# A change to a kernel

A Trainium2 kernel in Tile. Each change is traced through the code before it is run; then its result is given, and at the end why.

## The inputs

The reference program's inputs, by name, type and shape:

~~~text
L0_attn_x: float32 [8, 512, 128]
L0_attn_wq: float32 [128, 128]
L0_attn_bq: float32 [128]
L0_attn_wk: float32 [128, 128]
L0_attn_bk: float32 [128]
L0_attn_wv: float32 [128, 128]
L0_attn_bv: float32 [128]
L0_attn_wc: float32 [128, 128]
L0_attn_bc: float32 [128]
L0_ffn_router_w: float32 [8, 128]
L0_ffn_router_b: float32 [8]
L0_ffn_experts_inter: float32 [7, 128, 512]
L0_ffn_experts_out: float32 [7, 512, 128]
L1_attn_Wq: float32 [128, 128]
L1_attn_bq: float32 [128]
L1_attn_Wk: float32 [128, 128]
L1_attn_bk: float32 [128]
L1_attn_Wv: float32 [128, 128]
L1_attn_bv: float32 [128]
L1_attn_Wo: float32 [128, 128]
L1_attn_bo: float32 [128]
L1_ffn_signatures_raw: float32 [64, 128]
L1_ffn_knot_values: float32 [8]
L1_ffn_temperature: float32 [1]
L1_ffn_compress_w1: float32 [128, 32]
L1_ffn_compress_b1: float32 [32]
L1_ffn_compress_w2: float32 [32, 2]
L1_ffn_compress_b2: float32 [2]
L1_ffn_spline_w1: float32 [64, 2, 16]
L1_ffn_spline_b1: float32 [64, 16]
L1_ffn_spline_w2: float32 [64, 16, 1]
L1_ffn_spline_b2: float32 [64, 1]
L1_ffn_directions: float32 [64, 128]
L1_ffn_norm_gamma: float32 [128]
L1_ffn_norm_beta: float32 [128]
L1_ffn_output_scale: float32 [1]
L2_attn_Wq: float32 [128, 1024]
L2_attn_Wk: float32 [128, 1024]
L2_attn_Wv: float32 [128, 1024]
L2_attn_Wo: float32 [1024, 128]
L2_attn_bo: float32 [128]
L2_ffn_W: float32 [32, 128, 128]
L2_ffn_b: float32 [32, 128]
L2_ffn_ids: int32 [8]
L2_ffn_weights: float32 [8]
L3_attn_Wq: float32 [128, 128]
L3_attn_bq: float32 [128]
L3_attn_Wk: float32 [128, 128]
L3_attn_bk: float32 [128]
L3_attn_Wv: float32 [128, 128]
L3_attn_bv: float32 [128]
L3_ffn_gate_w: float32 [8, 128]
L3_ffn_w_up: float32 [8, 128, 512]
L3_ffn_w_down: float32 [8, 512, 128]
~~~

## The kernel

This version passes the check below. Parts that the changes do not touch are left out, as marked.

~~~python
from contextlib import ExitStack
import numpy as np
import concourse.bass as bass
import concourse.tile as tile
from concourse import mybir
F32 = mybir.dt.float32
I32 = mybir.dt.int32
AF = mybir.ActivationFunctionType
ALU = mybir.AluOpType
AX = mybir.AxisListType
PSUM = bass.MemoryType.PSUM
DRAM = bass.MemoryType.DRAM
P = 128
NB = 8
NT = 32
EPS = 1e-5
BIG = 3.0e38
CAP = 512
ROWS_Y = 2 * NB * 512
# ... lines 20 to 26 stand in the diff
ROWS = ["l0_bc", "l1_bv", "l1_bo", "gamma", "beta", "l2_bo", "l3_bv"]
COLS = {"l0_bq": (0, 1), "l0_bk": (1, 2), "l1_q": (2, 3), "l1_qs": (3, 4), "l1_k": (4, 5), "l1_ks": (5, 6),
        "l3_q": (6, 7), "l3_k": (7, 8), "l0_bv": (8, 9)}
CONST = {}
def _consts():
    p = np.arange(P, dtype=np.float32)
    parts = {
        "ident": np.eye(P, dtype=np.float32),
        "before": (p[:, None] < p[None, :]).astype(np.float32),
        "ones": np.ones((P, P), np.float32),
        "rev": np.tile(8.0 - np.arange(8, dtype=np.float32), (P, 1)),
        "part": p[:, None],
# ... lines 39 to 45 left out
    parts["summary"] = np.tile(np.where(seg[:, None] == seg[None, :], 0.0, -1e30).astype(np.float32), (4, 1))
# ... lines 47 to 49 left out
    at, arrays = 0, []
    for name, a in parts.items():
        CONST[name] = (at, at + a.shape[1])
        at += a.shape[1]
        arrays.append(a.astype(np.float32))
    return np.ascontiguousarray(np.concatenate(arrays, 1))
def _rope():
# ... lines 57 to 62 left out
    scale = np.float32(SEG_SCALE)
    return np.ascontiguousarray(np.stack([c * scale, s * scale, c, s], 1))
CONSTS = _consts()
ROPE = _rope()
def bc(ap, axis, n):
    a = ap.unsqueeze(axis)
    shape = list(a.shape)
    shape[axis] = n
    return a.to_broadcast(shape)
class Net:
    def __init__(self, ctx, tc, a, x_in, out):
        self.tc, self.nc, self.a, self.x_in, self.out = tc, tc.nc, a, x_in, out
        nc = self.nc
        keep = ctx.enter_context(tc.tile_pool(name="keep", bufs=1))
        self.keep = keep
        dram = ctx.enter_context(tc.tile_pool(name="dram", bufs=1, space=DRAM))
        self.x = [keep.tile([P, 4, P], F32, tag=f"x{b}", name=f"x{b}") for b in range(NB)]
        for b in range(NB):
            nc.sync.dma_start(out=self.x[b], in_=x_in[b].rearrange("(i p) d -> p i d", p=P))
        self.cst = keep.tile([P, CONSTS.shape[1]], F32, tag="cst", name="cst")
        nc.scalar.dma_start(out=self.cst, in_=a["consts"])
        self.rows = keep.tile([P, len(ROWS), P], F32, tag="rows", name="rows")
        nc.scalar.dma_start(out=self.rows, in_=a["rows"].partition_broadcast(P))
        self.cols = keep.tile([P, 9], F32, tag="cols", name="cols")
        nc.scalar.dma_start(out=self.cols, in_=a["cols"])
        self.ident = self.const("ident")
        self.half = keep.tile([P, 8], F32, tag="half", name="half")
        nc.gpsimd.memset(self.half, -0.5)
# ... lines 91 to 94 left out
    def distances(self):
        nc = self.nc
        self.dist = self.keep.tile([P, 512], F32, tag="dist", name="dist")
        nc.gpsimd.iota(self.dist, pattern=[[1, 512]], base=-384, channel_multiplier=-1, allow_small_or_imprecise_dtypes=True)
        self.ahead = self.keep.tile([P, 512], F32, tag="ahead", name="ahead")
# ... lines 100 to 102 left out
    def early(self, pool):
        self.xn = [pool.tile([P, 4, P], F32, tag=f"xn{b}", name=f"xn{b}") for b in range(NB)]
        self.xt = [pool.tile([P, 512], F32, tag=f"xt{b}", name=f"xt{b}") for b in range(NB)]
    def const(self, name):
        lo, hi = CONST[name]
        return self.cst[:, lo:hi]
# ... lines 109 to 113 left out
    def measure(self, srcs, bias=False):
# ... lines 115 to 127 left out
        pool.tensor_tensor(r0, ve, self.half[:, 0:n], ALU.pow)
# ... lines 129 to 138 left out
        return sm, rs
    def whiten(self, b, out=None, src=None):
        src = self.x[b] if src is None else src
        sm, rs = self.measure([src])
        xn = self.act.tile([P, 4, P], F32, tag="xn", name="xn") if out is None else out
# ... lines 144 to 165 stand in the diff
        for i in range(4):
            nc.tensor.transpose(pt[:, i * P : (i + 1) * P], xn[:, i, :], self.ident)
        xt = self.act.tile([P, 512], F32, tag="xt", name="xt") if out is None else out
        nc.scalar.copy(xt, pt)
        return xt
    def longer(self):
        return self.front.tile([P, 512], F32, tag="xta", name="xta")
    def plan(self, todo, at, *steps):
        box = [None]
        def call(step):
            box[0] = step(box[0])
        for n, step in zip(at, steps):
            todo.setdefault(n, []).append(lambda step=step: call(step))
    def l2_ffn_steps(self, b, w, bank, xn=None, xt=None):
        nc = self.nc
        def update(xt):
# ... lines 182 to 184 left out
            nc.gpsimd.tensor_tensor(self.x[b], self.x[b], bc(w["b"], 1, 4), ALU.add)
            flat = "p i d -> p (i d)"
            nc.vector.scalar_tensor_tensor(self.x[b].rearrange(flat), op.rearrange(flat), 0.5, self.x[b].rearrange(flat), ALU.mult, ALU.add)
        return [lambda _: self.whiten(b, xn), lambda xn: self.turned(xn, bank, xt), update]
    def l3_ffn_steps(self, b, w, bank, done=None):
        nc, small = self.nc, self.brief
        gw, wall = w
        box = {}
# ... lines 193 to 198 left out
        def choose(got):
            xt, pr = got
            return xt, box["steps"][1](pr)
        def choose_next(got):
            xt, found = got
            _, o1, o2 = box["steps"][2](found)
# ... lines 205 to 208 left out
        def apply(got, i, h):
            xt, sel = got
# ... lines 211 to 217 left out
            return got
        experts = [lambda got, i=i, h=h: apply(got, i, h) for i in range(4) for h in range(2)]
        return [lambda _: self.whiten(b), lambda xn: self.turned(xn, bank), route, choose, choose_next] + experts
    def first_max(self, pool, v, n, tag, oh=None):
# ... lines 222 to 225 left out
        nc.vector.tensor_tensor(r, v, bc(m, 2, 8), ALU.is_equal)
        nc.vector.tensor_tensor(r, r, bc(self.const("rev"), 1, n), ALU.mult)
# ... lines 228 to 230 left out
        nc.vector.tensor_tensor(oh, r, bc(f, 2, 8), ALU.is_equal)
        return oh
    def top2_steps(self, pool, lp, n, bias, tag, to=(None, None, None)):
        nc = self.nc
        def powers(_):
# ... lines 236 to 238 left out
            else:
                nc.vector.tensor_tensor(lg, lp, bc(bias, 1, n), ALU.add)
            m = pool.tile([P, n], F32, tag=tag + "lm", name="lm")
            nc.vector.tensor_reduce(m, lg, AX.X, ALU.max)
            nc.vector.tensor_tensor(lg, lg, bc(m, 2, 8), ALU.subtract)
            pr = pool.tile([P, n, 8], F32, tag=tag + "pr", name="pr") if to[0] is None else to[0]
            nc.scalar.activation(pr, lg, AF.Exp)
            return pr
        def largest(pr):
# ... lines 248 to 250 left out
            nc.vector.tensor_tensor(pr, pr, bc(s, 2, 8), ALU.mult)
            return pr, self.first_max(pool, pr, n, tag + "t1", to[1])
        def next_largest(got):
            pr, o1 = got
            p2 = pool.tile([P, n, 8], F32, tag=tag + "p2", name="p2")
            nc.vector.scalar_tensor_tensor(p2, o1, -2.0, pr, ALU.mult, ALU.add)
            return pr, o1, self.first_max(pool, p2, n, tag + "t2", to[2])
        return [powers, largest, next_largest]
    def l0_weights(self, pool):
# ... lines 260 to 270 left out
        w["w1"] = pool.tile([P, 7, 512], F32, tag="w1", name="w1")
        w["w2"] = pool.tile([P, 7, 4, P], F32, tag="w2", name="w2")
        for e in range(7):
            nc.sync.dma_start(out=w["w1"][:, e, :], in_=a["l0_w1"][e])
            nc.sync.dma_start(out=w["w2"][:, e], in_=a["l0_w2"][e].rearrange("(c p) h -> p c h", p=P))
# ... lines 276 to 280 left out
    def run(self, todo):
        for n in sorted(todo):
            for work in todo[n]:
                work()
    def returned(self, wk, yd, bufs):
        got = {}
        def load(b):
            for n in range(2):
                r = got[b, n] = wk.tile([P, 4, P], F32, tag=f"back{n}", name="r", bufs=bufs)
                lo = 512 * NB * n + 512 * b
                self.nc.sync.dma_start(out=r, in_=yd[lo : lo + 512, :].rearrange("(i p) d -> p i d", p=P))
        def both(b):
            self.nc.gpsimd.tensor_tensor(got[b, 0], got[b, 0], got[b, 1], ALU.add)
        def add(b):
            self.nc.vector.tensor_tensor(self.x[b], self.x[b], got[b, 0], ALU.add)
        return load, both, add
    def l0_block(self, w):
        nc, tc, a = self.nc, self.tc, self.a
        ALL = {*FIXED, mybir.EngineType.Pool}
        box = {}
        with ExitStack() as c:
            pool = c.enter_context(tc.tile_pool(name="f0", bufs=1))
            acc = c.enter_context(tc.tile_pool(name="f0r", bufs=1, space=PSUM))
            def at(todo, n, work, *args):
                todo.setdefault(n, []).append(lambda: work(*args))
            def banks(ps):
                return lambda name, shape=(P, 512): ps.tile(list(shape), F32, tag="mm", name=name)
            def routed(todo, g, n, wk, bank):
                r = {}
                def logits(k):
                    b = 2 * g + k
                    nc.sync.dma_start(out=self.xd[512 * b : 512 * b + 512, 0:P].rearrange("(i p) d -> p i d", p=P), in_=self.xn[b])
# ... lines 313 to 316 left out
                def begin():
                    r["steps"] = self.top2_steps(pool, r["lp"], 8, w["rb"], "h")
                    r["got"] = r["steps"][0](None)
                def largest():
                    r["got"] = r["steps"][1](r["got"])
                def finish():
                    pr, o1, o2 = r["steps"][2](r["got"])
# ... lines 324 to 327 left out
                    mask = r["mask"] = pool.tile([P, 8, 8], F32, tag="mask", name="mask")
                    nc.vector.tensor_tensor(mask, o1, o2, ALU.add)
                    r["o2"] = o2
                    if g == 0:
                        box["pw"] = pool.tile([P, NT, 8], F32, tag="pw", name="pw")
                        box["past"] = None
                    pw = box["pw"][:, 8 * g : 8 * g + 8, :]
                    nc.vector.scalar_tensor_tensor(pw, pr, 0.5, mask, ALU.mult, ALU.mult)
# ... lines 336 to 350 stand in the diff
                        if g:
                            nc.vector.tensor_tensor(sums, sums, box["past"], ALU.add)
                        box["past"] = sums
                def digits():
                    val, rank, ok, hi, lo, on = (pool.tile([P, 8, 8], F32, tag=t, name=t) for t in ("val", "rank", "ok", "hi", "lo", "on"))
                    nc.vector.tensor_copy(rank, r["rk"])
                    nc.vector.scalar_tensor_tensor(
                        val, r["o2"], float(NT * P), bc(self.const("token")[:, 8 * g : 8 * g + 8], 2, 8), ALU.mult, ALU.add)
                    nc.vector.scalar_tensor_tensor(ok, rank, float(CAP), r["mask"], ALU.is_lt, ALU.mult)
# ... lines 360 to 364 left out
                def tabulate(half):
                    ts = slice(4 * half, 4 * half + 4)
                    if g == half == 0:
                        box["tb"] = acc.tile([112, 224], F32, tag="tb", name="tb")
                    ha = wk.tile([P, 4, 7, 16], F32, tag="ha", name="ha", bufs=2)
                    nc.vector.tensor_tensor(ha, bc(r["hi"][:, ts, 0:7], 3, 16), bc(bc(self.const("high"), 1, 4), 2, 7), ALU.is_equal)
                    (nc.vector if g == 3 else nc.gpsimd).tensor_tensor(ha, ha, bc(r["val"][:, ts, 0:7], 3, 16), ALU.mult)
                    lb = wk.tile([P, 4, 7, 32], F32, tag="lb", name="lb", bufs=2)
                    nc.vector.tensor_tensor(lb, bc(r["lo"][:, ts, 0:7], 3, 32), bc(bc(self.const("low"), 1, 4), 2, 7), ALU.is_equal)
                    return ha, lb
                def enter(half, made):
                    ha, lb = made
                    for t in range(4):
                        nc.tensor.matmul(
                            box["tb"], lhsT=ha[:, t].rearrange("p e a -> p (e a)"), rhs=lb[:, t].rearrange("p e b -> p (e b)"),
# ... lines 380 to 393 stand in the diff
                v = pool.tile([P, 7, 4], F32, tag="v", name="v")
                for e in range(7):
                    nc.sync.dma_start(out=v[:, e, :], in_=tab[16 * e : 16 * e + 16, 32 * e : 32 * e + 32].rearrange("a (b s) -> a b s", s=4))
                second = pool.tile([P, 7, 4], F32, tag="second", name="second")
                nc.vector.tensor_scalar(second, v, NT * P + 0.5, -float(NT * P), ALU.is_gt, ALU.mult)
# ... lines 399 to 403 left out
                nc.vector.scalar_tensor_tensor(free, v, 0.5, self.const("spare").rearrange("p (e s) -> p e s", s=4), ALU.is_lt, ALU.mult)
                dst = box["dst"] = pool.tile([P, 7, 4], I32, tag="dst", name="dst")
                nc.vector.scalar_tensor_tensor(dst, v, -1.0, free, ALU.add, ALU.add)
            def self_part(b):
                for i in range(4):
                    t, x = 4 * b + i, self.x[b][:, i, :]
                    nc.vector.scalar_tensor_tensor(x, self.xn[b][:, i, :], box["pw"][:, t, 7:8], x, ALU.mult, ALU.add)
            def experts(wk, ps, n, beside):
# ... lines 412 to 422 left out
                def turn(e):
                    gp = ps.tile([P, 512], F32, tag="mm", name="gp")
                    for s in range(4):
                        nc.tensor.transpose(gp[:, s * P : (s + 1) * P], gs[e][:, s, 0:P], self.ident)
                    gts[e] = wk.tile([P, 512], F32, tag="gt", name="gt")
                    nc.vector.tensor_copy(gts[e], gp)
                def inner(e):
                    h = hs[e] = wk.tile([P, 4, 512], F32, tag="h", name="h")
                    for ic in range(4):
                        hp = ps.tile([P, 512], F32, tag="hp", name="hp")
                        nc.tensor.matmul(hp, lhsT=w["w1"][:, e, ic * P : (ic + 1) * P], rhs=gts[e], start=True, stop=True)
# ... lines 434 to 437 left out
                def outer(e):
                    op = ps.tile([P, 4, P], F32, tag="mm", name="op")
                    for s in range(4):
                        for ic in range(4):
                            nc.tensor.matmul(op[:, s, :], lhsT=hs[e][:, ic, s * P : (s + 1) * P], rhs=w["w2"][:, e, ic, :], start=(ic == 0), stop=(ic == 3))
                    y = ys[e] = wk.tile([P, 4, P], F32, tag="y", name="y", bufs=3)
                    for s in range(4):
                        nc.scalar.activation(y[:, s, :], op[:, s, :], AF.Copy, scale=gs[e][:, s, P + e : P + e + 1])
# ... lines 446 to 448 left out
                turn(0)
                for e in range(7):
                    inner(e)
                    if e < 6:
                        turn(e + 1)
# ... lines 454 to 458 left out
                    for k, work in enumerate(beside):
                        if k * 7 // len(beside) == e:
                            work()
            def attention(todo, g, n, wk, bank):
                wa = w["a"]
                qk, vs, soft = {}, {}, {}
                def project(k, m):
                    b = 2 * g + k
                    if k == m == 0:
# ... lines 468 to 473 stand in the diff
                def values(k):
                    b = 2 * g + k
                    nc.gpsimd.tensor_copy(soft["firsts"][:, 2, 16 * k : 16 * k + 16], self.xt[b][:, ::32])
# ... lines 477 to 482 stand in the diff
                    sc = bank("sc", (P, 4, 32))
                    for i in range(4):
                        for j in range(4):
# ... lines 486 to 491 stand in the diff
                    nc.vector.tensor_tensor(s, sc, bc(m, 2, 32), ALU.subtract)
                def powers(k):
                    nc.scalar.activation(soft[k], soft[k], AF.Exp, scale=SEG_SCALE if k < 2 else 1.0)
                def divide(k):
                    s, p, n = soft[k], (P, P, 32)[k], (4, 4, 1)[k]
# ... lines 497 to 499 left out
                    nc.vector.tensor_tensor(s, s, bc(r, 2, 32), ALU.mult)
# ... lines 501 to 508 left out
                def summary():
# ... lines 510 to 515 left out
                    nc.vector.scalar_tensor_tensor(s[:, 0, :], vp[:, 1, 0:32], SEG_SCALE, self.const("summary")[0:32], ALU.mult, ALU.add)
                    m = wk.tile([32, 1], F32, tag="m1", name="m")
                    nc.vector.tensor_reduce(m, s, AX.X, ALU.max)
                    nc.vector.tensor_tensor(s, s, bc(m, 2, 32), ALU.subtract)
                def spread():
                    gp = bank("gp", (32, P))
                    nc.tensor.matmul(gp, lhsT=soft[2], rhs=vs[2], start=True, stop=True)
# ... lines 523 to 546 stand in the diff
                box["wvc"] = pool.tile([P, P], F32, tag="wvc", name="wvc")
                nc.scalar.copy(box["wvc"], vc)
                wb = pool.tile([P, P], F32, tag="wb", name="wb")
                nc.vector.tensor_scalar(wb, self.const("ones"), self.col("l0_bv"), 2.0, ALU.mult, ALU.mult)
                bp = bank("bp", (P, P))
# ... lines 552 to 554 left out
            def places():
                own = box["own"] = pool.tile([P, 1024], F32, tag="own", name="own")
                nc.gpsimd.memset(own, 0.0)
                nc.gpsimd.tensor_copy(own[0:32].rearrange("s (t q) -> s t q", q=32), bc(self.ident[0:32, 0:32], 2, 32))
                nc.gpsimd.memset(own[32:33], 1.0)
                for name, n, shape in (("go", 2, [P, P]), ("diag", 4, [P, 4, P])):
                    box[name] = [pool.tile(shape, F32, tag=f"{name}{k}", name=name) for k in range(n)]
                    for t in box[name]:
                        nc.gpsimd.memset(t, 0.0)
            ordered = tc.manual_schedule
# ... lines 565 to 572 stand in the diff
                fold(bank)
                w1 = self.l1_ffn_weights(self.keep)
            with tc.tile_pool(name="f0w", bufs=2) as wk, tc.tile_pool(name="f0e", bufs=2, space=PSUM) as ps, ordered(engines=FIXED):
                experts(wk, ps, 0, [lambda b=b: self_part(b) for b in range(NB)])
            with tc.tile_pool(name="f0m", bufs=2) as wk, tc.tile_pool(name="f0c", bufs=7, space=PSUM) as ps, ordered(engines=ALL):
# ... lines 578 to 594 stand in the diff
                w2, more = box["w2"]
                w3, steps = self.l3_ffn_weights(self.keep, wk, ps)
                parts = [lambda b=b: self_part(b) for b in range(NB)]
                experts(wk, ps, 1, [work for works in zip(parts, steps, more(ps)) for work in works] + [more(ps)[8]])
        return w1, w2, w3
    def apart(self, group, ins):
        self.tc.declare_no_dep(ins, group=group, reason="rows apart")
        self.tc.add_to_no_dep_group(group, ins)
# ... lines 603 to 623 stand in the diff
        w = {}
        def load(name, shape, src, eng=nc.sync):
            w[name] = pool.tile(shape, F32, tag="w_" + name, name=name)
            eng.dma_start(out=w[name], in_=src)
            return w[name]
        raw = load("raw", [P, 64], a["l1_sig"])
        kn = load("kn", [P, 8], a["l1_knots"].partition_broadcast(P))
        tm = load("tm", [P, 1], a["l1_temp"].partition_broadcast(P))
        load("os", [P, 1], a["l1_oscale"].partition_broadcast(P))
        load("cw1", [P, 32], a["l1_cw1"])
        load("cb1", [32, 1], a["l1_cb1"])
        load("cw2", [32, 2], a["l1_cw2"])
        load("cb2", [P, 2], a["l1_cb2"].partition_broadcast(P))
# ... lines 637 to 669 left out
        w["comp"] = [pool.tile([P, 4, 2], F32, tag=f"w_comp{b}", name="comp") for b in range(NB)]
        return w
    def l1_ffn_front(self, b, w, bank, room):
        nc = self.nc
        def squeeze(xt):
            hp = bank("hp", (32, 512))
            nc.tensor.matmul(hp, lhsT=w["cw1"], rhs=xt, start=True, stop=True)
            ht = room("ht", (512,))[0:32, :]
            nc.scalar.activation(ht, hp, AF.Gelu, bias=w["cb1"])
            return ht
        def finish(ht):
            cp = bank("cp", (P, 4, 2))
            for i in range(4):
                nc.tensor.matmul(cp[:, i, :], lhsT=ht[:, i * P : (i + 1) * P], rhs=w["cw2"], start=True, stop=True)
            for n in range(2):
                nc.scalar.activation(w["comp"][b][:, :, n], cp[:, :, n], AF.Tanh, bias=w["cb2"][:, n : n + 1])
        return [squeeze, finish]
    def l1_ffn_steps(self, b, w, bank, room, xn, xt):
        nc, box = self.nc, {}
# ... lines 689 to 694 left out
        def powers(s):
            e = box["e"] = room("e", (4, 8))
            nc.scalar.activation(e, s, AF.Exp, scale=w["nrt"])
# ... lines 698 to 706 left out
        def lookup():
            eq, pr = room("eq", (32, 7)), room("pr", (32, 2, 7))
            v.tensor_tensor(eq, bc(box["y"], 2, 7), bc(self.const("knots"), 1, 32), ALU.is_equal)
            v.tensor_tensor(pr, bc(eq, 2, 2), bc(w["tab"], 1, 32), ALU.mult)
# ... lines 711 to 718 left out
        def first(name):
            g, m, f, r = box["g"], room("m", (4,)), room("fm", (4,)), room("r", (4, 8))
            o = box[name] = room(name, (4, 8))
            v.tensor_reduce(m, g, AX.X, ALU.max)
            v.tensor_tensor(r, g, bc(m, 2, 8), ALU.is_equal)
            v.tensor_tensor(r, r, bc(self.const("rev"), 1, 4), ALU.mult)
            v.tensor_reduce(f, r, AX.X, ALU.max)
            v.tensor_tensor(o, r, bc(f, 2, 8), ALU.is_equal)
        def pick():
            sp = scores(1, 8, 72)
            sel, sg = room("sel", (4, 8, 8)), room("sg", (4, 8))
            v.tensor_tensor(sel, sp.rearrange("p i (c l) -> p i c l", l=8), bc(box["oc"], 3, 8), ALU.mult)
            v.tensor_reduce(sg, sel.rearrange("p i c l -> p i l c"), AX.X, ALU.add)
            box["sg"] = sg
        def outer():
            first("ol")
            sel = box["sel"] = room("sel", (4, 8, 8))
            v.tensor_tensor(sel, bc(box["oc"], 3, 8), bc(box["ol"], 2, 8), ALU.mult)
        def turn():
            tp = bank("tp", (P, 2, P))
            for n in range(2):
                nc.tensor.transpose(tp[:, n, :], box["sel"][:, 2 * n : 2 * n + 2].rearrange("p i c l -> p (i c l)"), self.ident)
            ot = box["ot"] = room("ot", (2, P))
            nc.scalar.copy(ot, tp)
# ... lines 743 to 747 left out
        def spline():
            pa, c = table(0, 65), w["comp"][b]
            hh, h2, mg = room("hh", (4, 16)), room("h2", (4, 16)), room("mg", (4,))
            v.tensor_tensor(hh, pa[:, :, 0:16], bc(c[:, :, 0], 2, 16), ALU.mult)
            v.tensor_tensor(h2, pa[:, :, 16:32], bc(c[:, :, 1], 2, 16), ALU.mult)
# ... lines 753 to 759 left out
        def direct():
            pa = table(65, NPAR)
            z = box["z"] = room("z", (4, P))
            for i in range(4):
                v.scalar_tensor_tensor(z[:, i, :], pa[:, i, :], box["mg"][:, i : i + 1], xn[:, i, :], ALU.mult, ALU.add)
            nc.gpsimd.tensor_tensor(self.x[b], self.x[b], bc(w["gh"][:, 1, :], 1, 4), ALU.add)
        def update():
            z = box["z"]
            v.tensor_tensor(z, z, bc(w["gh"][:, 0, :], 1, 4), ALU.mult)
            v.tensor_tensor(self.x[b], self.x[b], z, ALU.add)
        steps = [lambda: powers(scores(0, 0, 8)), places, lookup, gates, lambda: first("oc"), pick, lambda: powers(box["sg"]), places, lookup,
                 gates, outer, turn, spline, direct, lambda: self.whiten(b, box["z"], box["z"]), update]
        return [lambda _, step=step: step() for step in steps]
    def l1_block(self, w, w2, room, pool_w):
        nc, tc, a = self.nc, self.tc, self.a
        LAG = 11
# ... lines 776 to 780 left out
        with ExitStack() as c:
# ... lines 782 to 786 left out
            for n in range(2):
                q = pool.tile([P, 4, 512], F32, tag=f"q{n}", name="q")
                nc.gpsimd.memset(q, 0.0)
                qs.append(q)
# ... lines 791 to 794 left out
                ks.append(k)
                va = pool.tile([P, 4, 16, 32], F32, tag=f"va{n}", name="va")
                nc.gpsimd.memset(va, 1.0)
                vas.append(va)
                s = dram.tile([9, 16, 512], F32, tag=f"sq{n}", name="sq", bufs=1)
                nc.sync.dma_start(out=s[8], in_=a["zero"].rearrange("(h n) -> h n", n=512))
                scrs.append(s)
# ... lines 802 to 804 left out
            def bank(name, shape=(P, 512)):
                return ps.tile(list(shape), F32, tag="s2", name=name, bufs=4)
            def after(n, work, *args):
                later.setdefault(n, []).append((work, args))
            def project(b, m, bank):
                names = (("l1_q", "l1_qs"), ("l1_k", "l1_ks"))[m]
                t = []
                for r in range(2):
                    pp = bank("pp")
                    nc.tensor.matmul(pp, lhsT=wp[:, 2 * m + r, :], rhs=self.xt[b], start=True, stop=True)
                    u = pool.tile([P, 512], F32, tag=f"rt{r}", name="rt")
                    nc.vector.scalar_tensor_tensor(u, pp, self.col(names[r]), rope[:, 2 * m + r, :], ALU.add, ALU.mult)
                    t.append(u)
# ... lines 818 to 822 left out
                to = (qs, ks)[m][b % 2]
                for j in range(4):
                    nc.sync.dma_start(out=to[32 * j : 32 * j + rows], in_=s[0:rows, 4 * j : 4 * j + 4, :])
            def values(b, bank):
# ... lines 827 to 829 left out
                nc.vector.tensor_tensor(vas[b % 2][:, :, :, 0:8], vp.rearrange("p i (h d) -> p i h d", d=8), bc(bv, 1, 4), ALU.add)
            def first(b, g, i, h):
                q, k = qs[b % 2], ks[b % 2]
                s = ps.tile([P, 2, 512], F32, tag="s1", name="s1", bufs=2)
                for jj in range(2):
                    cut = slice(32 * (2 * h + jj), 32 * (2 * h + jj) + 32)
                    nc.tensor.matmul(s[:, jj, :], lhsT=q[cut, g, i * P : (i + 1) * P], rhs=k[cut, g, :], start=True, stop=True)
                nc.vector.tensor_reduce(nms[b, g // 2][:, i, 2 * h : 2 * h + 2, g % 2], s, AX.X, ALU.max, negate=True)
            def maxima(b, half):
                nm = nms.pop((b, half))
                ct = bank("ct", (8, 512))
                for t in range(4):
                    nc.tensor.transpose(ct[:, t * P : (t + 1) * P], nm[:, t].rearrange("p j g -> p (j g)"), self.ident)
                cs = wk.tile([8, 512], F32, tag="cs", name="cs", bufs=1)
                nc.scalar.copy(cs, ct)
                sm = dram.tile([8, 512], F32, tag="sm", name="sm")
                nc.sync.dma_start(out=sm, in_=cs)
                nc.sync.dma_start(out=qs[b % 2][8::32, 2 * half : 2 * half + 2, :], in_=sm.rearrange("(j g) n -> j g n", g=2))
# ... lines 848 to 856 left out
            def weigh(n, b, g):
# ... lines 858 to 863 left out
                nc.scalar.copy(os, o)
                after(n + 1, turn, n + 1, b, g, os)
            def turn(n, b, g, os):
                at = ats[b]
                tp = bank("tp", (P, 4, 4, 32))
                for i in range(4):
                    nc.tensor.transpose(tp[:, i].rearrange("p j r -> p (j r)"), os[:, i * P : (i + 1) * P], self.ident)
                rc = wk.tile([P, 4, 4], F32, tag="rc", name="rc")
                nc.vector.reciprocal(rc, tp[:, :, :, 8])
                nc.vector.tensor_tensor(
                    at[:, :, 32 * g : 32 * g + 32].rearrange("p i (j d) -> p i j d", d=8), tp[:, :, :, 0:8], bc(rc, 3, 8), ALU.mult)
                if g == 3:
                    after(n + 1, back, n + 1, b)
# ... lines 877 to 883 left out
            def leave(b, tt):
# ... lines 885 to 889 left out
            with tc.tile_pool(name="f0t", bufs=1) as wt, tc.tile_pool(name="f0d", bufs=7, space=PSUM) as pt, tc.manual_schedule(engines=FIXED):
# ... lines 891 to 893 left out
            ps = c.enter_context(tc.tile_pool(name="anp", bufs=1, space=PSUM))
            units = [(b, g, i) for b in range(NB) for g in range(4) for i in range(4)]
            for b in range(NB):
                n = 32 * b
                enter = [lambda _, b=b: self.whiten(b, self.xn[b]), lambda xn, b=b: self.turned(xn, bank, self.xt[b]),
                         lambda _, b=b: project(b, 0, bank), lambda _, b=b: project(b, 1, bank), lambda _, b=b: values(b, bank)]
# ... lines 900 to 903 left out
            for b in range(2):
                n = 32 * (NB + b) - 50
                self.plan(todo, (n - 10, n - 5, n - 3, n - 1), lambda _, b=b: self.whiten(b, self.xn[b]),
                          lambda xn, b=b: self.turned(xn, bank, self.xt[b]), *self.l1_ffn_front(b, w, bank, room))
# ... lines 908 to 915 left out
            with tc.manual_schedule(engines={mybir.EngineType.PE, mybir.EngineType.Activation, mybir.EngineType.DVE}):
                for n in range(len(units) + LAG + 5):
                    one = units[n] if 0 <= n < len(units) else None
                    two = units[n - LAG] if LAG <= n < len(units) + LAG else None
                    if one and one[1] % 2 == 0 and one[2] == 0:
                        nms[one[0], one[1] // 2] = wk.tile([P, 4, 4, 2], F32, tag="nm", name="nm")
                    if two and two[1:] == (0, 0):
                        ats[two[0]] = wk.tile([P, 4, P], F32, tag="at", name="at")
# ... lines 924 to 937 left out
    def l3_block(self, w2, w3, out):
        nc, tc, l3 = self.nc, self.tc, self.l3
        with ExitStack() as c:
            pool = c.enter_context(tc.tile_pool(name="an", bufs=1))
            wk = c.enter_context(tc.tile_pool(name="anw", bufs=2))
            ps = c.enter_context(tc.tile_pool(name="anp", bufs=1, space=PSUM))
            l3.room(pool)
            qs, ks, vas = l3.qs, l3.ks, l3.vas
            def bank(name, shape=(P, 512)):
                return ps.tile(list(shape), F32, tag="tp", name=name, bufs=3)
            scores, maxima, rcs, probs, expos, outs, ats = {}, {}, {}, {}, {}, {}, {}
            def score(n, h):
# ... lines 950 to 975 left out
            def turn(n, h):
                banks = []
                for j in (2 * h, 2 * h + 1):
                    tp = bank("tp", (P, 4, P))
                    for kt in range(4):
                        nc.tensor.transpose(tp[:, kt, :], probs[n][j][:, kt * P : (kt + 1) * P], self.ident)
                    banks.append(tp)
                return banks
# ... lines 984 to 993 left out
                        ats[b] = wk.tile([P, 4, P], F32, tag="at", name="at")
# ... lines 995 to 1020 left out
            def also(n, work, *args):
# ... lines 1022 to 1034 left out
            with tc.manual_schedule(engines={mybir.EngineType.PE, mybir.EngineType.Activation, mybir.EngineType.DVE}):
                for n in range(last + 20):
                    here, prev, two = 0 <= n < last, 0 <= n - 1 < last, 0 <= n - 2 < last
# ... lines 1038 to 1065 left out
    def l2_ffn_weights(self, pool, wk):
        nc, a = self.nc, self.a
        w = {}
        ids = wk.tile([P, 8], I32, tag="ids", name="ids")
        nc.scalar.dma_start(out=ids, in_=a["l2_ids"].partition_broadcast(P))
        idc = wk.tile([8, 1], I32, tag="idc", name="idc")
        nc.scalar.dma_start(out=idc, in_=a["l2_ids"].rearrange("(k o) -> k o", o=1))
        wt = wk.tile([P, 8], F32, tag="wt", name="wt")
        nc.scalar.dma_start(out=wt, in_=a["l2_wts"].partition_broadcast(P))
        wc = wk.tile([8, 1], F32, tag="wc", name="wc")
        nc.scalar.dma_start(out=wc, in_=a["l2_wts"].rearrange("(k o) -> k o", o=1))
        fi = wk.tile([P, 8], F32, tag="fids", name="fi")
        nc.vector.tensor_copy(fi, ids)
        nc.vector.tensor_scalar(fi, fi, float(P), self.const("part"), ALU.mult, ALU.add)
        at = wk.tile([P, 8], I32, tag="at", name="at")
        nc.vector.tensor_copy(at, fi)
        gs = []
        for n in range(8):
            g = wk.tile([P, P], F32, tag=f"g{n}", name="g")
            nc.gpsimd.indirect_dma_start(
                out=g, out_offset=None, in_=a["l2_w"], in_offset=bass.IndirectOffsetOnAxis(ap=at[:, n : n + 1], axis=0))
            gs.append(g)
        gb = wk.tile([8, P], F32, tag="gb", name="gb")
        nc.gpsimd.indirect_dma_start(
            out=gb, out_offset=None, in_=a["l2_b"], in_offset=bass.IndirectOffsetOnAxis(ap=idc, axis=0))
        w["w"] = pool.tile([P, P], F32, tag="we", name="we")
        w["b"] = pool.tile([P, P], F32, tag="bh", name="bh")
        def more(ps):
            def add(n):
                if n == 0:
                    nc.vector.tensor_scalar(w["w"], gs[0], wt[:, 0:1], None, ALU.mult)
                else:
                    nc.vector.scalar_tensor_tensor(w["w"], gs[n], wt[:, n : n + 1], w["w"], ALU.mult, ALU.add)
            def bias():
                wb = wk.tile([8, P], F32, tag="wb8", name="wb")
                nc.vector.tensor_scalar(wb, self.const("ones")[0:8, :], wc, None, ALU.mult)
                bp = ps.tile([P, P], F32, tag="f3", name="bp", bufs=1)
                nc.tensor.matmul(bp, lhsT=wb, rhs=gb, start=True, stop=True)
                nc.vector.tensor_scalar(w["b"], bp, 0.5, None, ALU.mult)
            return [lambda n=n: add(n) for n in range(8)] + [bias]
        return w, more
    def l2_block(self, pool_w, w1, w2, w3, xt0):
# ... lines 1108 to 1114 left out
        with ExitStack() as c:
            pool = c.enter_context(tc.tile_pool(name="a2", bufs=1))
            wk = c.enter_context(tc.tile_pool(name="a2w", bufs=2))
            ps = c.enter_context(tc.tile_pool(name="a2p", bufs=1, space=PSUM))
            bias = pool.tile([P, 16, 512], F32, tag="bias", name="bias")
            def bank(name, shape=(P, 512)):
                return ps.tile(list(shape), F32, tag="mm", name=name, bufs=4)
            qs, ks, vs, es, mins, sums, rbs, turned, atts = {}, {}, {}, {}, {}, {}, {}, {}, {}
            def project(n):
                b, at = n // 8, n % 8 * P
                outs = []
                for made, m in ((qs, 0), (ks, 1)):
                    pp = bank("pp")
# ... lines 1128 to 1131 left out
            def values(n):
# ... lines 1133 to 1141 left out
            def score(n, i):
# ... lines 1143 to 1167 left out
            def turn(n, m):
                if m == 4:
                    blocks = [(jj, i, 2) for jj in range(2) for i in (2, 3)]
                else:
                    blocks = [(m // 2, i, 1) for i in (1, 2, 3)] + [(m // 2, 3, 3)] if m % 2 else [(m // 2, i, 0) for i in range(4)]
                if n not in turned:
                    turned[n] = wk.tile([P, 5, 512], F32, tag="pt", name="pt")
                tp = bank("tp", (P, 4, P))
                for k, (jj, i, kt) in enumerate(blocks):
                    nc.tensor.transpose(tp[:, k, :], block(n, jj, i, kt), self.ident)
                to = turned[n][:, m, :].rearrange("p (k q) -> p k q", q=P)
                return lambda: nc.scalar.copy(to, tp)
# ... lines 1180 to 1205 left out
            def leave(b):
# ... lines 1207 to 1220 left out
            for b in range(NB):
# ... lines 1222 to 1225 left out
                if b >= 2:
                    xn, xt = l3.lend("xn", (4, P)), l3.lend("xt", (512,))
                    self.plan(todo, (n - 23, n - 20, n - 19, n - 18), lambda _, b=b, xn=xn: self.whiten(b, xn),
                              lambda xn, xt=xt: self.turned(xn, bank, xt), *self.l1_ffn_front(b, w1, bank, l3.lend))
# ... lines 1230 to 1244 left out
            with tc.manual_schedule(engines={mybir.EngineType.PE, mybir.EngineType.Activation, mybir.EngineType.DVE}):
                for n in range(-4, last + 4):
                    here, prev, two = 0 <= n < last, 1 <= n <= last, 2 <= n <= last + 1
# ... lines 1248 to 1276 left out
    def l3_ffn_weights(self, pool, wk, ps):
# ... lines 1278 to 1281 left out
        got = {}
        def load(e):
# ... lines 1284 to 1286 left out
        def multiply(e):
            if e + 2 < 8:
                load(e + 2)
            pp = ps.tile([P, P], F32, tag="f3", name="pp", bufs=1)
# ... lines 1291 to 1296 left out
class L3Front:
# ... lines 1298 to 1301 left out
        self.wk = ctx.enter_context(tc.tile_pool(name="l3w", bufs=1))
# ... lines 1303 to 1337 left out
    def project(self, b, m, xt, bank):
        net, nc = self.net, self.net.nc
        pp = bank("pp")
        nc.tensor.matmul(pp, lhsT=self.wp[:, m, :], rhs=xt, start=True, stop=True)
        u = self.wk.tile([P, 512], F32, tag="pu", name="pu")
        nc.scalar.activation(u, pp, AF.Identity, bias=net.col("l3_k") if m else self.bq, scale=1.0 if m else SEG_SCALE)
        s = self.dram.tile([8, 16, 512], F32, tag="sk", name="sk")
        nc.sync.dma_start(out=s.rearrange("d h n -> (d h) n"), in_=u)
        to = (self.qs, self.ks)[m][b % 2]
# ... lines 1347 to 1349 left out
    def values(self, b, xt, bank):
# ... lines 1351 to 1355 left out
def program(tc, a, x_in, out):
    with ExitStack() as ctx:
        net = Net(ctx, tc, a, x_in, out)
        with tc.tile_pool(name="early", bufs=1) as early:
            net.early(early)
            with tc.tile_pool(name="w0", bufs=1) as pw:
                w1, w2, w3 = net.l0_block(net.l0_weights(pw))
            with tc.tile_pool(name="room", bufs=1) as rp, tc.tile_pool(name="w1", bufs=1) as pw:
# ... lines 1364 to 1366 left out
        net.act = ctx.enter_context(tc.tile_pool(name="act", bufs=2))
        net.l3 = L3Front(net, ctx)
        with tc.tile_pool(name="w2", bufs=1) as pw:
            net.l2_block(pw, w1, w2, w3, xt0)
        net.l3_block(w2, w3, out)
def _packed(w, swap):
    w = np.asarray(w)
    heads = w.reshape(w.shape[0], 4, 4, 8)
    if swap:
        heads = np.concatenate([heads[..., 4:], heads[..., :4]], -1)
# ... lines 1377 to 1426 left out
~~~

## The check

Each version is built for the chip and then run in the instruction-level simulator with its race detector on. The run must end, and the outputs must be finite and agree with the reference within bounds. A version can fail by a data race, a semaphore race, a deadlock, NaN or inf, wrong values, a read of memory that it has not written, or a refusal by the build. The simulator fills memory that was never written with NaN and refuses most reads of bytes that still belong to an earlier tile. Tile gives a tile its slot at its first write; tiles of one tag take their slots in the order in which the code first writes them, while other ready work may be reordered; a deadlock over slots is found when the kernel is built.

## Change 1, to the kernel above

~~~diff
--- before.py
+++ after.py
@@ -20,7 +20,7 @@
 ROUND = 12582912.0
 SEG_SCALE = float(np.float32(1.0) / np.sqrt(np.float32(8.0)))
 NPAR = 193
-PAIR, GAP = 8, 6
+PACE = 24
 L1F_PLACES = (0, 2, 4, 6, 8, 10, 11, 13, 15, 17, 19, 20, 22, 24, 26, 31)
 FIXED = {mybir.EngineType.PE, mybir.EngineType.Activation, mybir.EngineType.DVE}
 L1F_TAIL = (0, 1, 2, 3, 4, 5, 6, 7, 8, 9, 10, 11, 12, 13, 14, 17)
@@ -144,22 +144,27 @@
         for i in range(4):
             self.nc.gpsimd.tensor_scalar(xn[:, i, :], src[:, i, :], sm[:, i : i + 1], rs[:, i : i + 1], ALU.subtract, ALU.mult)
         return xn
-    def pair(self, todo, g, n, bank, gap, *also):
+    def pair(self, todo, g, n, bank):
         nc, got = self.nc, []
         def scale(k):
             (nb, rs), b = got[0], 2 * g + k
             for i in range(4):
                 t = 4 * k + i
                 nc.scalar.activation(self.xn[b][:, i, :], self.x[b][:, i, :], AF.Identity, bias=nb[:, t : t + 1], scale=rs[:, t : t + 1])
-        def at(n, work):
-            todo.setdefault(n, []).append(work)
+        def turn(k):
+            pt = bank("pt")
+            for i in range(4):
+                nc.tensor.transpose(pt[:, i * P : (i + 1) * P], self.xn[2 * g + k][:, i, :], self.ident)
+            got.append(pt)
+        def keep(k):
+            nc.scalar.copy(self.xt[2 * g + k], got[1 + k])
+        def at(n, work, *args):
+            todo.setdefault(n, []).append(lambda: work(*args))
         at(n, lambda: got.append(self.measure([self.x[2 * g], self.x[2 * g + 1]], True)))
         for k in range(2):
-            b = 2 * g + k
-            at(n + gap + 2 * k, lambda k=k: scale(k))
-            at(n + gap + 3 + 2 * k, lambda b=b: self.turned(self.xn[b], bank, self.xt[b]))
-            for delay, work in also:
-                at(n + gap + 3 + 2 * k + delay, lambda b=b, work=work: work(b))
+            at(n + 6.5 + 2 * k, scale, k)
+            at(n + 8.6 + 2 * k, turn, k)
+            at(n + 10.5 + 0.7 * k, keep, k)
     def turned(self, xn, bank, out=None):
         nc = self.nc
         pt = bank("pt")
@@ -336,15 +341,22 @@
                     nc.sync.dma_start(out=self.xd[1024 * g : 1024 * g + 1024, P : P + 8].rearrange("(i p) e -> p i e", p=P), in_=pw)
                 def ranks():
                     mask = r["mask"]
+                    part = pool.tile([P, 2, 2, 8], F32, tag="part", name="part")
+                    quad = pool.tile([P, 8], F32, tag="quad", name="quad")
+                    pairs = mask.rearrange("p (a b c) e -> p a b c e", a=2, b=2)
+                    nc.vector.tensor_tensor(part, pairs[:, :, :, 0, :], pairs[:, :, :, 1, :], ALU.add)
+                    nc.vector.tensor_tensor(quad, part[:, 0, 0, :], part[:, 0, 1, :], ALU.add)
                     rk = r["rk"] = bank("rk", (P, 8, 8))
+                    to = rk.rearrange("p (a b c) e -> p a b c e", a=2, b=2)
+                    ones = self.const("ones")
                     nc.tensor.matmul(
                         rk.rearrange("p i e -> p (i e)"), lhsT=self.const("before"), rhs=mask.rearrange("p i e -> p (i e)"),
                         start=True, stop=False, skip_group_check=True)
                     if g:
-                        nc.tensor.matmul(rk, lhsT=self.const("ones"), rhs=bc(box["past"], 1, 8), start=False, stop=False, skip_group_check=True)
-                    for t in range(7):
-                        nc.tensor.matmul(
-                            rk[:, t + 1 : 8, :], lhsT=self.const("ones"), rhs=bc(mask[:, t, :], 1, 7 - t), start=False, stop=(t == 6), skip_group_check=True)
+                        nc.tensor.matmul(rk, lhsT=ones, rhs=bc(box["past"], 1, 8), start=False, stop=False, skip_group_check=True)
+                    nc.tensor.matmul(rk[:, 1::2, :], lhsT=ones, rhs=mask[:, 0::2, :], start=False, stop=False, skip_group_check=True)
+                    nc.tensor.matmul(to[:, :, 1, :, :], lhsT=ones, rhs=bc(part[:, :, 0, :], 2, 2), start=False, stop=False, skip_group_check=True)
+                    nc.tensor.matmul(rk[:, 4:8, :], lhsT=ones, rhs=bc(quad, 1, 4), start=False, stop=True, skip_group_check=True)
                     if g < 3:
                         sums = pool.tile([P, 8], F32, tag=f"past{g % 2}", name="past")
                         nc.vector.tensor_reduce(sums, mask.rearrange("p i e -> p e i"), AX.X, ALU.add)
@@ -380,14 +392,13 @@
                             start=(g == half == t == 0), stop=(g == 3 and half == 1 and t == 3), skip_group_check=True)
                 def tables(half):
                     r[half] = tabulate(half)
-                at(todo, n + 1, logits, 0)
-                at(todo, n + 3, logits, 1)
-                for k, work in ((5, begin), (7, largest), (8, finish), (9, ranks), (11, digits)):
-                    at(todo, n + k, work)
-                at(todo, n + 12, tables, 0)
-                at(todo, n + 13, tables, 1)
-                at(todo, n + 14, lambda: enter(0, r[0]))
-                at(todo, n + 15, lambda: enter(1, r[1]))
+                at(todo, n, logits, 0)
+                at(todo, n + 1.5, logits, 1)
+                for t, work in ((2.1, begin), (3.1, largest), (4.9, finish), (7.1, ranks), (8.6, digits)):
+                    at(todo, n + t, work)
+                for half in range(2):
+                    at(todo, n + 10 + 1.7 * half, tables, half)
+                    at(todo, n + 12.5 + 1.7 * half, lambda half=half: enter(half, r[half]))
             def slots():
                 tab = pool.tile([112, 224], F32, tag="tab", name="tab")
                 nc.vector.tensor_copy(tab, box["tb"])
@@ -468,6 +479,8 @@
                         soft["firsts"] = wk.tile([P, 3, 32], F32, tag="firsts", name="firsts")
                     pp = bank("pp")
                     nc.tensor.matmul(pp, lhsT=wa[:, m, :], rhs=self.xt[b], start=True, stop=True)
+                    return pp
+                def keep(k, m, pp):
                     t = qk[k, m] = wk.tile([P, 512], F32, tag=f"qk{m}", name="qk")
                     nc.scalar.activation(t, pp, AF.Identity, bias=self.col(("l0_bq", "l0_bk")[m]))
                     nc.gpsimd.tensor_copy(soft["firsts"][:, m, 16 * k : 16 * k + 16], t[:, ::32])
@@ -477,6 +490,8 @@
                     pp = bank("pp", (P, 4, P))
                     for i in range(4):
                         nc.tensor.matmul(pp[:, i, :], lhsT=self.xt[b][:, i * P : (i + 1) * P], rhs=box["wvc"], start=True, stop=True)
+                    return pp
+                def keep_values(k, pp):
                     vs[k] = wk.tile([P, 4, P], F32, tag="v", name="v")
                     nc.scalar.copy(vs[k], pp)
                 def score(k):
@@ -486,6 +501,8 @@
                             s0 = i * P + 32 * j
                             nc.tensor.matmul(
                                 sc[32 * j : 32 * j + 32, i, :], lhsT=qk[k, 0][:, s0 : s0 + 32], rhs=qk[k, 1][:, s0 : s0 + 32], start=True, stop=True)
+                    return sc
+                def shift(k, sc):
                     m = wk.tile([P, 4], F32, tag="m4", name="m")
                     nc.vector.tensor_reduce(m, sc, AX.X, ALU.max)
                     s = soft[k] = wk.tile([P, 4, 32], F32, tag="s4", name="s")
@@ -523,24 +540,31 @@
                     soft["go"] = box["go"][g % 2]
                     nc.vector.tensor_copy(soft["go"][0:32, :], gp)
                 def leave(k):
-                    x, op = self.x[2 * g + k], bank("op", (P, 4, P))
+                    op = bank("op", (P, 4, P))
                     for i in range(4):
                         s0 = 16 * k + 4 * i
                         nc.tensor.matmul(op[:, i, :], lhsT=box["own"][:, 32 * s0 : 32 * s0 + P], rhs=soft["go"], start=True, stop=False)
                         nc.tensor.matmul(op[:, i, :], lhsT=soft[k][:, i, :], rhs=vs[k][:, i, :], start=False, stop=True)
+                    return op
+                def gain(k, op):
+                    x = self.x[2 * g + k]
                     nc.vector.tensor_tensor(x, x, op, ALU.add)
+                def two(t, first, u, then, *args):
+                    got = []
+                    at(todo, n + t, lambda: got.append(first(*args)))
+                    at(todo, n + u, lambda: then(*args, got[0]))
                 for k in range(2):
-                    at(todo, n + 2 * k, project, k, 0)
-                    at(todo, n + 2 * k, project, k, 1)
-                    at(todo, n + 2 * k + 1, values, k)
-                    at(todo, n + 3 + 2 * k, score, k)
-                    at(todo, n + 4 + 2 * k, powers, k)
-                    at(todo, n + 6 + 2 * k, divide, k)
-                    at(todo, n + 10 + 2 * k, leave, k)
-                at(todo, n + 4, summary)
-                at(todo, n + 5, powers, 2)
-                at(todo, n + 7, divide, 2)
-                at(todo, n + 9, spread)
+                    two(1.8 * k, project, 1 + 1.8 * k, keep, k, 0)
+                    two(0.9 + 1.8 * k, project, 1.9 + 1.8 * k, keep, k, 1)
+                    two(3.6 + 2.4 * k, score, 5.3 + 2.4 * k, shift, k)
+                    two(4.8 + 2.4 * k, values, 6.3 + 2.4 * k, keep_values, k)
+                    at(todo, n + 6 + 2.4 * k, powers, k)
+                    at(todo, n + 6.4 + 2.4 * k, divide, k)
+                    two(10.4 + 1.8 * k, leave, 12.4 + 1.8 * k, gain, k)
+                at(todo, n + 7.4, summary)
+                at(todo, n + 8.7, powers, 2)
+                at(todo, n + 9.1, divide, 2)
+                at(todo, n + 10, spread)
             def fold(bank):
                 vc = bank("vc", (P, P))
                 nc.tensor.matmul(vc, lhsT=w["a"][:, 2, :], rhs=w["a"][:, 3, :], start=True, stop=True)
@@ -565,8 +589,8 @@
             with tc.tile_pool(name="f0a", bufs=7, space=PSUM) as ps, tc.tile_pool(name="f0b", bufs=2) as wk, ordered(engines=ALL):
                 todo, bank = {}, banks(ps)
                 for g in range(4):
-                    self.pair(todo, g, PAIR * g, bank, GAP)
-                    routed(todo, g, PAIR * g + GAP + 3, wk, bank)
+                    self.pair(todo, g, 12 * g, bank)
+                    routed(todo, g, 12 * g + 12, wk, bank)
                 self.run(todo)
                 slots()
                 places()
@@ -578,17 +602,17 @@
                 todo, bank = {}, banks(ps)
                 load, both, add = self.returned(wk, self.yds[0], 3)
                 self.zeros(1)
-                at(todo, 55, lambda: box.__setitem__("w2", self.l2_ffn_weights(self.keep, pool)))
-                for b in range(NB):
-                    at(todo, 10 * b - 20, load, b)
-                    at(todo, 10 * b, both, b)
-                    at(todo, 10 * b + 1, add, b)
+                at(todo, 1.5 * PACE, lambda: box.__setitem__("w2", self.l2_ffn_weights(self.keep, pool)))
                 for g in range(4):
-                    n = 20 * g + 12
-                    self.pair(todo, g, n, bank, 7)
-                    attention(todo, g, n + 11, wk, bank)
-                    self.pair(todo, g, n + 26, bank, 7)
-                    routed(todo, g, n + 36, wk, bank)
+                    n = PACE * g
+                    for k in range(2):
+                        at(todo, n - 30, load, 2 * g + k)
+                        at(todo, n + 1.3 * k, both, 2 * g + k)
+                        at(todo, n + 1.5 + 1.3 * k, add, 2 * g + k)
+                    self.pair(todo, g, n + 3.5, bank)
+                    attention(todo, g, n + 15, wk, bank)
+                    self.pair(todo, g, n + 30.5, bank)
+                    routed(todo, g, n + 42.5, wk, bank)
                 self.run(todo)
                 slots()
             with tc.tile_pool(name="f0w", bufs=2) as wk, tc.tile_pool(name="f0e", bufs=2, space=PSUM) as ps, ordered(engines=FIXED):
@@ -603,21 +627,24 @@
     def l0_tail(self, w1, wk, bank, enter):
         todo = {}
         load, both, add = self.returned(wk, self.yds[1], 4)
-        for b in range(NB):
-            for n, work in ((5 * b - 15, load), (5 * b, both), (5 * b + 1, add)):
-                todo.setdefault(n, []).append(lambda b=b, work=work: work(b))
+        def at(n, work, *args):
+            todo.setdefault(n, []).append(lambda: work(*args))
         for g in range(4):
-            heads = [self.l1_ffn_front(b, w1, bank, lambda name, shape, b=b: wk.tile([P, *shape], F32, tag=f"{name}{b % 2}", name=name))
-                     for b in (2 * g, 2 * g + 1)]
-            hts = {}
-            self.pair(todo, g, 10 * g + 7, bank, 6, (1, lambda b, heads=heads, hts=hts: hts.__setitem__(b, heads[b % 2][0](self.xt[b]))),
-                      (3, lambda b, heads=heads, hts=hts: heads[b % 2][1](hts[b])))
+            n = 11 * g
+            for k in range(2):
+                b = 2 * g + k
+                at(n - 30, load, b)
+                at(n + 1.3 * k, both, b)
+                at(n + 1.5 + 1.3 * k, add, b)
+                squeeze, finish = self.l1_ffn_front(b, w1, bank, lambda name, shape, k=k: wk.tile([P, *shape], F32, tag=f"{name}{k}", name=name))
+                self.plan(todo, (n + 15.5 + 1.5 * k, n + 18 + 1.5 * k), lambda _, b=b, squeeze=squeeze: squeeze(self.xt[b]), finish)
+            self.pair(todo, g, n + 3.5, bank)
         for b in range(2):
             twin = lambda name, shape, b=b: wk.tile([P, *shape], F32, tag=f"{name}{b}", name=name)
-            n = 21 + b
-            self.plan(todo, [n + 2 * k for k in L1F_TAIL], *self.l1_ffn_steps(b, w1, bank, twin, self.xn[b], self.xt[b]))
-        n = 22 + 2 * L1F_TAIL[-1]
-        self.plan(todo, (n, n + 6, n + 7, n + 7, n + 8), lambda _: self.whiten(0, self.xn[0]), lambda xn: self.turned(xn, bank, self.xt[0]), *enter)
+            n = 21 + 1.7 * b
+            self.plan(todo, [n + 3.4 * k for k in L1F_TAIL], *self.l1_ffn_steps(b, w1, bank, twin, self.xn[b], self.xt[b]))
+        n = 22 + 3.4 * L1F_TAIL[-1]
+        self.plan(todo, (n, n + 9, n + 10, n + 10, n + 12), lambda _: self.whiten(0, self.xn[0]), lambda xn: self.turned(xn, bank, self.xt[0]), *enter)
         self.run(todo)
     def l1_ffn_weights(self, pool):
         nc, a = self.nc, self.a
~~~

### Trace

**Step 1. The diff in order.**
- Constants: `PAIR, GAP` go and `PACE = 24` comes.
- - `pair`: the `also` hooks and `turned` are replaced by `turn` (PSUM tag "mm") and `keep` (copy to `xt[b]`) at fractional times; `scale` stays, at a new time.
- `ranks`: new tiles `part` [P,2,2,8] and `quad` [P,8] in pool f0. Seven prefix matmuls into `rk` become three.
- `routed`: new times, up to n+14.2.
- `attention`: `project`, `values`, `score` and `leave` split into a PE half and an evacuating half, joined by `two`.
- `l0_block`: phase 1 pace 12, phase 2 pace 24, loads at n-30.
- `l0_tail`: pace 11, loads at n-30, front steps through `plan`, tail factor 3.4.

**Step 2. Does the shorter matmul chain still form prefix sums?** `rk[t]` needs `before`@mask[t] plus the masks of all earlier tiles. The three additions are:
- `rk[:, 1::2, :]` gets mask[t-1] for t = 1, 3, 5, 7.
- `to[:, :, 1, :, :]` is t = 2, 3 with part[0,0] = m0+m1, and t = 6, 7 with part[1,0] = m4+m5.
- `rk[:, 4:8, :]` gets quad = part[0,0]+part[0,1] = m0..m3.

By hand, t=1: m0. t=2: m0+m1. t=3: m2+m0+m1. t=4: quad. t=5: m4+quad. t=6: m4+m5+quad. t=7: m6+m4+m5+quad. All eight are right, and the values are small integers.

**Step 3. Shapes and bits of that chain.** `part[:, :, 0, :]` is [P,2,8]; `bc(..., 2, 2)` makes it [P,2,2,8], the shape of `to[:, :, 1, :, :]`. `bc(quad, 1, 4)` is [P,4,8]. Moving operands lie in SBUF, the output is 64 fp32 columns of one bank, and every partition step is one row. The first matmul has `start=True` over all 64 columns, so it clears the bits and sets them on every column. By the Trainium skill's PSUM page, later matmuls without the flag then add where the bit is set. No other group opens in that bank while `rk` lives. The last `stop=True` covers only tiles 4..7, but `stop` has no effect on bits by the same page, and `skip_group_check` is set.

**Step 4. `part` and `quad`, one slot each.** DVE writes them and PE reads them inside the same `ranks` call. The next `ranks` is 12 or 24 units later, so the slot's release never stands behind its next writer in the ordered queues.

**Step 5. `pair`, index into `got`.** Times are measure 0, scale(0) 6.5, scale(1) 8.5, turn(0) 8.6, keep(0) 10.5, turn(1) 10.6, keep(1) 11.2. At keep(0), `got` is [measure, pt0], so `got[1]` exists. At keep(1), `got[2]` is pt1. Arguments pass through `*args`, so late binding of `k` is not a risk. The measured tiles live 8.5 units. In phase 2, pair1(g) holds its pair from 24g+3.5 to 12 and pair2(g-1) from 6.5 to 15: two sets. The old times also overlapped two (20g+12..21 and 18..27). The pool line of `measure` is left out.

**Step 6. Phase 1 order.** `keep` ends at 12g+11.2 and logits are at 12g+12 and 13.5. Then begin 14.1, largest 15.1, finish 16.9, ranks 19.1, digits 20.6, tables 22 and 23.7, enter 24.5 and 26.2. Group g+1 starts logits at 24. Its begin at 26.1 writes the one-slot tiles whose readers ended by 20.6, and its digits at 32.6 come after tables(1) at 23.7. `ha` and `lb` hold two slots for two halves. The `tb` enters run in order with a single `start`.

**Step 7. Attention, relative to n.** Project 0, 0.9, 1.8, 2.7. Keep 1, 1.9, 2.8, 3.7. Score 3.6 and 6. Values 4.8 and 7.2. Shift 5.3 and 7.7. Powers 6 and 8.4. Keep_values 6.3 and 8.7. Divide 6.4 and 8.8. Summary 7.4, powers(2) 8.7, divide(2) 9.1, spread 10. Leave 10.4 and 12.2. Gain 12.4 and 14.2.

Could `summary` read `firsts` before it is full? Row 2 is written by `values` at 4.8 and 7.2 and rows 0 and 1 by `keep` up to 3.7, all before 7.4. `firsts` is created in project(0,0). `vs[k]` is written at 6.3 and 8.7, before `leave`. Each `two` call has its own `got`.

**Step 8. Phase 2 between stages.** For group g the adds are at 1.5 and 2.8, the measure at 3.5, xt kept at 14 and 14.7, attention from 15 and gain at 27.4 and 29.2. The second measure is at 30.5, xt kept at 41 and 41.7, and logits from 42.5. Each consumer follows its producer in the code, so Tile's semaphores order the bytes.

**Step 9. PSUM slots, seven of "mm" plus `tb`.** Modulo 24: pt 12.1–14, 14.1–14.7, 15.1–17, 17.1–17.7; pp from 15 to 18.7; sc0 18.6–20.3; lp 18.5–20.6; vp0 19.8–21.3; rk 25.6–27.1; op 25.4–27.4 and 27.2–29.2. About four are live at once, with temporaries of `summary` on top. The evacuation halves do not exhaust seven.

**Step 10. Load slots: do `back0`/`back1` run out?** Phase 2 has `bufs=3`. Loads 0 and 1 are at -30, loads 2 and 3 at -6, the first release of a `back0` slot at add(0) = 1.5. Load 3 is a fourth tile and must wait. It is a DMA on SP, which is neither in `ALL` nor in `FIXED`. What add(0) needs is `both(0)` and loads 0 and 0', issued earlier. For a middle group, load(2g+3) waits for add(2g), whose loads came 24 units before. Ordered DVE and Pool work ahead of add(2g) includes routed(g-2). Its SP DMAs only copy `xn` and `pw` out to `xd`, and nothing in DVE order before add(2g) reads those results. No cycle forms even with SP in order.

In the tail, `bufs=4`: loads 0..5 precede time 0, load 4 waits for add(0) and load 5 for add(1). These too depend only on older loads. Group 3's loads at 3 wait for adds 2 and 3. The queue drains.

**Step 11. Tail order.** xt is kept at n+14 and 14.7. Squeeze is at 15.5 and 17, finish at 18 and 19.5. The `ht0` and `ht1` tags recur 11 later, after release. L1 steps for b=0 start at 21 and for b=1 at 22.7, after `comp` is written. `L1F_TAIL` has 16 entries for 16 steps. update(0) is at 78.8 and whiten(0) at 79.8, then turned, the two projections and values at 88.8, 89.8, 89.8, 91.8. `xn[0]` is overwritten only after its last reader.

**Step 12. Names and space.** Every printed use of `PAIR` and `GAP` is replaced. The additions are 128 + 32 bytes per partition.

**Step 13. Weighing.** No printed line yields a fault. The riskiest access is the extra load waiting for a `back` slot (step 10). It closes because `add` depends only on earlier loads and SP is outside the manual schedule. Left-out parts of `measure`, `divide` and `summary` leave some doubt about slots. The forecast is that this version passes.

Verdict before the run: it passes the check (chance of passing: 83 in 100).

### Result

The version passed the check.

## Why change 1 passed

A near version read memory that it had not written, or went out of bounds:

~~~text
RuntimeError: Attempt to read data for sbuf tensor firsts_1425 (id: 269) accessed memory that's potentially conflicting with
  - gt_1191 (line 438, 
~~~

From that version to this one:

~~~diff
--- before.py
+++ after.py
@@ -562,8 +562,8 @@
                     at(todo, n + 6.4 + 2.4 * k, divide, k)
                     two(10.4 + 1.8 * k, leave, 12.4 + 1.8 * k, gain, k)
-                at(todo, n + 6.8, summary)
-                at(todo, n + 8.2, powers, 2)
-                at(todo, n + 8.7, divide, 2)
-                at(todo, n + 9.6, spread)
+                at(todo, n + 7.4, summary)
+                at(todo, n + 8.7, powers, 2)
+                at(todo, n + 9.1, divide, 2)
+                at(todo, n + 10, spread)
             def fold(bank):
                 vc = bank("vc", (P, P))
~~~

The place most easily broken is `firsts`, filled in pieces by both halves of a group. `keep` writes rows 0 and 1 of the two 16-column pieces at n+1, 1.9, 2.8 and 3.7. `values` writes row 2 through `soft["firsts"][:, 2, 16 * k : 16 * k + 16]` at `4.8 + 2.4 * k`, that is n+4.8 and n+7.2. `at(todo, n + 7.4, summary)` comes after the last of these.

The near version traced `summary` at n+6.8, before `values(1)` at n+7.2. `run` walks `sorted(todo)`, so the read in `summary`, whose line is left out, was traced with columns 16 to 31 of row 2 not yet written in that tile. Those bytes likely still belonged to `gt`, a tile of the expert stage before, and the message names `firsts_1425` against `gt_1191`. Which instruction read it is not printed, but only the times of `summary`, `powers`, `divide` and `spread` for the summary path differ.

The deciding rule comes from the stated check: most reads of bytes that still belong to an earlier tile are refused, and the message shows that this one was. By itself Tile orders a read only after writes already traced, so none of the waits that it adds could mend the early read.

The new `ranks` chain also holds: its three products give each tile the sum of all earlier masks.

The trace in hindsight. The forecast was right. Step 7 closed the point that mattered, although step 13 ranked the `back` slots as the riskiest: it asked whether `summary` could read `firsts` too early and closed it with writes "up to 3.7" and "4.8 and 7.2", all before 7.4, the exact margin that the near version lacked. The run settles the open doubts of steps 5, 9, 10 and 13: slots of `measure`, `divide`, `summary` and the `back` tiles cause no deadlock. Steps 5, 9 and 11 leaned in part on left-out lines: the pool of `measure`, the banks of `summary`, and the caller's `enter` steps. Chip behaviour is not run.

To carry over. When a schedule keyed by times is respaced, compute the time of the last piece written into each tile filled in parts, for every k, and check that the first whole-tile reader comes later.
